# Weight preparation of the masked hex-convolution kernel: tap gathering for all three filters placed on the Scalar engine, with the start-up order of Scalar and Pool adjusted

A Trainium2 kernel in raw Bass, reviewed for correctness before it was run.

## The reference

~~~python
import numpy as np
import jax
import jax.numpy as jnp
def _softmax(x, axis=-1):
    return jax.nn.softmax(x, axis=axis)
def _gelu(x):
    return jax.nn.gelu(x, approximate=True)
def _silu(x):
    return jax.nn.silu(x)
def _sigmoid(x):
    return jax.nn.sigmoid(x)
def _layernorm(x, axis=-1, eps=1e-5):
    m = jnp.mean(x, axis=axis, keepdims=True)
    v = jnp.var(x, axis=axis, keepdims=True)
    return (x - m) / jnp.sqrt(v + eps)
def _scatter_add(tgt, idx, src, axis=0):
    return tgt.at[idx].add(src)
def _segment_sum(src, seg, n):
    return jax.ops.segment_sum(src, seg, n)
kernel_name = 'mk_conv_preact_d1_conv_nchw64_01a86f'
def setup_inputs(seed: int = 0):
    np.random.seed(seed)
    _w = jnp.asarray
    def _rec_inputs():
        import jax
        import jax.numpy as jnp
        _gk = jax.random.key(seed)
        x = -0.000125 + 0.9999 * jax.random.normal(jax.random.fold_in(_gk, 1), (2048, 64, 16, 16), jnp.float32)
        return x
    x = _rec_inputs()
    def _L0_conv_setup():
        import jax
        import jax.numpy as jnp
        import numpy as np
        DST_R = np.array([1, 1, 2, 3, 4, 4, 6, 7, 8, 10, 11, 12, 14, 14, 15, 16, 17, 17, 16, 15, 14, 14, 12, 10, 8, 6, 4, 4, 3, 2])
        DST_C = np.array([3, 5, 7, 9, 10, 11, 13, 13, 14, 15, 15, 16, 15, 16, 15, 14, 13, 11, 9, 7, 6, 5, 3, 2, 1, 0, 0, 1, 1, 2])
        SRC_R = np.array([13, 13, 14, 15, 16, 16, 6, 7, 8, 10, 11, 12, 2, 2, 3, 4, 5, 5, 4, 3, 2, 2, 12, 10, 8, 6, 16, 16, 15, 14])
        SRC_C = np.array([15, 5, 7, 9, 10, 11, 1, 1, 2, 3, 3, 4, 3, 4, 3, 2, 1, 11, 9, 7, 6, 5, 15, 14, 13, 12, 12, 13, 13, 14])
        _UP = np.zeros((4, 4), np.float32)
        _UP[[0, 0, 1, 2, 2], [0, 1, 1, 1, 2]] = 1
        _LEFT = np.zeros((4, 4), np.float32)
        _LEFT[[1, 2, 2, 2, 3], [1, 0, 1, 2, 1]] = 1
        _RIGHT = np.zeros((4, 4), np.float32)
        _RIGHT[[1, 2, 2, 2, 3], [1, 1, 2, 3, 3]] = 1
        def _out_mask():
            m = np.ones((16, 16), np.float32)
            for i in range(9):
                m[i, 7 + i:16] = 0
            for i in range(7):
                m[9 + i, 0:i + 1] = 0
            m[0, 4:7] = 0
            m[1, 6:8] = 0
            m[2, 8] = 0
            m[3, 9] = 0
            m[6, 12] = 0
            m[7, 13] = 0
            m[8, 14] = 0
            m[9, 14] = 0
            m[10, 14] = 0
            m[11, 15] = 0
            m[13:, 14:] = 0
            m[15, 13] = 0
            m[15, 7:9] = 0
            m[13, 5] = 0
            m[14, 6] = 0
            m[8, 0] = 0
            m[9, 1] = 0
            m[7, 0] = 0
            m[3, 0] = 0
            m[0:3, 0:2] = 0
            m[0, 2] = 0
            return m
        OUT_MASK = _out_mask()
        def _conv(x, w, b):
            y = jax.lax.conv_general_dilated(x, w, window_strides=(2, 2), padding='VALID', dimension_numbers=('NCHW', 'OIHW', 'NCHW'))
            return y + b[None, :, None, None]
        key = jax.random.key(seed)
        ks = jax.random.split(key, 7)
        B, C, O = (2048, 64, 64)
        x = jax.random.normal(ks[0], (B, C, 16, 16), dtype=jnp.float32)
        w_up = jax.random.normal(ks[1], (O, C, 4, 4), dtype=jnp.float32) * 0.05
        b_up = jax.random.normal(ks[2], (O,), dtype=jnp.float32) * 0.05
        w_left = jax.random.normal(ks[3], (O, C, 4, 4), dtype=jnp.float32) * 0.05
        b_left = jax.random.normal(ks[4], (O,), dtype=jnp.float32) * 0.05
        w_right = jax.random.normal(ks[5], (O, C, 4, 4), dtype=jnp.float32) * 0.05
        b_right = jax.random.normal(ks[6], (O,), dtype=jnp.float32) * 0.05
        return {'x': x, 'w_up': w_up, 'b_up': b_up, 'w_left': w_left, 'b_left': b_left, 'w_right': w_right, 'b_right': b_right}
    _L0_conv_all = _L0_conv_setup()
    _L0_conv_in = {k: v for k, v in _L0_conv_all.items() if k in ('w_up', 'b_up', 'w_left', 'b_left', 'w_right', 'b_right', )}
    del _L0_conv_all
    return {
        "x": x,
        "L0_conv_w_up": _L0_conv_in["w_up"],
        "L0_conv_b_up": _L0_conv_in["b_up"],
        "L0_conv_w_left": _L0_conv_in["w_left"],
        "L0_conv_b_left": _L0_conv_in["b_left"],
        "L0_conv_w_right": _L0_conv_in["w_right"],
        "L0_conv_b_right": _L0_conv_in["b_right"],
    }
def reference(x, L0_conv_w_up, L0_conv_b_up, L0_conv_w_left, L0_conv_b_left, L0_conv_w_right, L0_conv_b_right):
    import jax
    import jax.numpy as jnp
    def _L0_conv_ref(x, w_up, b_up, w_left, b_left, w_right, b_right):
        import jax
        import jax.numpy as jnp
        import numpy as np
        DST_R = np.array([1, 1, 2, 3, 4, 4, 6, 7, 8, 10, 11, 12, 14, 14, 15, 16, 17, 17, 16, 15, 14, 14, 12, 10, 8, 6, 4, 4, 3, 2])
        DST_C = np.array([3, 5, 7, 9, 10, 11, 13, 13, 14, 15, 15, 16, 15, 16, 15, 14, 13, 11, 9, 7, 6, 5, 3, 2, 1, 0, 0, 1, 1, 2])
        SRC_R = np.array([13, 13, 14, 15, 16, 16, 6, 7, 8, 10, 11, 12, 2, 2, 3, 4, 5, 5, 4, 3, 2, 2, 12, 10, 8, 6, 16, 16, 15, 14])
        SRC_C = np.array([15, 5, 7, 9, 10, 11, 1, 1, 2, 3, 3, 4, 3, 4, 3, 2, 1, 11, 9, 7, 6, 5, 15, 14, 13, 12, 12, 13, 13, 14])
        _UP = np.zeros((4, 4), np.float32)
        _UP[[0, 0, 1, 2, 2], [0, 1, 1, 1, 2]] = 1
        _LEFT = np.zeros((4, 4), np.float32)
        _LEFT[[1, 2, 2, 2, 3], [1, 0, 1, 2, 1]] = 1
        _RIGHT = np.zeros((4, 4), np.float32)
        _RIGHT[[1, 2, 2, 2, 3], [1, 1, 2, 3, 3]] = 1
        def _out_mask():
            m = np.ones((16, 16), np.float32)
            for i in range(9):
                m[i, 7 + i:16] = 0
            for i in range(7):
                m[9 + i, 0:i + 1] = 0
            m[0, 4:7] = 0
            m[1, 6:8] = 0
            m[2, 8] = 0
            m[3, 9] = 0
            m[6, 12] = 0
            m[7, 13] = 0
            m[8, 14] = 0
            m[9, 14] = 0
            m[10, 14] = 0
            m[11, 15] = 0
            m[13:, 14:] = 0
            m[15, 13] = 0
            m[15, 7:9] = 0
            m[13, 5] = 0
            m[14, 6] = 0
            m[8, 0] = 0
            m[9, 1] = 0
            m[7, 0] = 0
            m[3, 0] = 0
            m[0:3, 0:2] = 0
            m[0, 2] = 0
            return m
        OUT_MASK = _out_mask()
        def _conv(x, w, b):
            y = jax.lax.conv_general_dilated(x, w, window_strides=(2, 2), padding='VALID', dimension_numbers=('NCHW', 'OIHW', 'NCHW'))
            return y + b[None, :, None, None]
        xp = jnp.pad(x, ((0, 0), (0, 0), (1, 1), (1, 1)))
        xp = xp.at[:, :, DST_R, DST_C].set(xp[:, :, SRC_R, SRC_C])
        up = _conv(xp, w_up * jnp.asarray(_UP), b_up)
        left = _conv(xp, w_left * jnp.asarray(_LEFT), b_left)
        right = _conv(xp, w_right * jnp.asarray(_RIGHT), b_right)
        B, O = (up.shape[0], up.shape[1])
        out = jnp.zeros((B, O, 16, 16), x.dtype)
        out = out.at[:, :, 0::2, 0::2].set(up)
        out = out.at[:, :, 1::2, 0::2].set(left)
        out = out.at[:, :, 1::2, 1::2].set(right)
        return out * jnp.asarray(OUT_MASK)
    def _gn(v, G=32, eps=1e-5):
        B_, C_, H_, W_ = v.shape
        g = v.reshape(B_, G, C_ // G, H_, W_)
        m = jnp.mean(g, axis=(2, 3, 4), keepdims=True)
        s = jnp.var(g, axis=(2, 3, 4), keepdims=True)
        return ((g - m) / jnp.sqrt(s + eps)).reshape(v.shape)
    def _ln_c(v, eps=1e-6):
        m = jnp.mean(v, axis=1, keepdims=True)
        s = jnp.var(v, axis=1, keepdims=True)
        return (v - m) / jnp.sqrt(s + eps)
    def _ln_t(v, eps=1e-5):
        m = jnp.mean(v, axis=-1, keepdims=True)
        s = jnp.var(v, axis=-1, keepdims=True)
        return (v - m) / jnp.sqrt(s + eps)
    def _to_tokens(v):
        B_, C_, H_, W_ = v.shape
        return v.reshape(B_, C_, H_ * W_).transpose(0, 2, 1)
    def _from_tokens(t, like):
        B_, C_, H_, W_ = like.shape
        return t.transpose(0, 2, 1).reshape(B_, C_, H_, W_)
    x = x + _L0_conv_ref(_gn(x), L0_conv_w_up, L0_conv_b_up, L0_conv_w_left, L0_conv_b_left, L0_conv_w_right, L0_conv_b_right)
    return x
_drawn_inputs = setup_inputs
def setup_inputs(seed=0):
    import zlib
    import numpy as np
    out = dict(_drawn_inputs(seed))
    spreads = {}
    factors = {'L0_conv_b_up': 3.672, 'L0_conv_b_left': 3.646, 'L0_conv_b_right': 3.064}
    for name, (base, spread) in spreads.items():
        noise = np.random.default_rng([zlib.crc32(name.encode()), seed]).standard_normal(out[name].shape)
        drawn = base * np.exp(spread * noise) if base else spread * noise
        out[name] = jnp.asarray(drawn.astype(out[name].dtype))
    for name, factor in factors.items():
        out[name] = (out[name] * factor).astype(out[name].dtype)
    return out
~~~

## The kernel before

This version failed with a data race:

~~~text
RaceCondition: Serialization hazard (Pool instruction with Q7 core 4 reading SBUF partitions 64-79 then Pool instruction with Q7 core 0 reading SBUF partitions 64-79): the earlier instruction is Pool instruction #9 and engine Pool is only synchronized with Pool instructions through #8 when the current instruction issues; two Q7 cores both reading, or both writing, the same 16 SBUF partitions at the same time can corrupt data and hang the Pool engine (seen on trn2 hardware). Make the Pool engine wait for the earlier instruction's completion before it issues the current one.
Earlier instruction:
I-4907 :  PL TensorScalarAffineSelect out=[dt.float32@ident_set:[[64, 128], [1, 64]]] in=[R[Pool_val_1065353216_4908], dt.float32@ident_set:[[64, 128], [1, 64]]] base=-64 pattern=[[-1, 64]] channel_multiplier=1 compare_op=AluOpType.not_equal fill_value=nan  update:S[identity]++1
Current instruction:
I-4920 :  PL TensorCopy wait:S[w_loaded1]>=16 out=[dt.float32@tn1_set+315392:[[4896, 64], [1, 64]]] in=[dt.float32@tn1_set+313349:[[4896, 64], [16, 64]]] 
~~~

~~~python
from contextlib import ExitStack
import concourse.bass as bass
import numpy as np
from concourse import mybir
F32 = mybir.dt.float32
F16 = mybir.dt.float16
ALU = mybir.AluOpType
ACT = mybir.ActivationFunctionType
AX = mybir.AxisListType
P = 128
B, C, HW = 2048, 64, 16
PIX = HW * HW
G = 16
NCHUNK = B // (2 * G)
SLOTS = 8
LAG = 2
GD = 8
GD0 = 10
EPS = 1e-5
GROUP = 2 * PIX
TP = 18
T_PAIR = 17 * TP
def t_at(r, c):
    return TP * (r - 1) + c
UP, LEFT, RIGHT = range(3)
TAPS = [
    [(0, 0), (0, 1), (1, 1), (2, 1), (2, 2)],
    [(1, 1), (2, 0), (2, 1), (2, 2), (3, 1)],
    [(1, 1), (2, 1), (2, 2), (2, 3), (3, 3)],
]
OUT_AT = [(0, 0), (1, 0), (1, 1)]
NT = 5
NTAP = 3 * NT
BANKS = [
    [(UP, 2, 0, 3, 2, 1, 6), (UP, 3, 0, 2, 2, 1, 6)],
    [(LEFT, 2, 0, 2, 2, 1, 6), (LEFT, 3, 1, 2, 2, 1, 6), (LEFT, 1, 1, 2, 5, 2, 4)],
    [(RIGHT, 3, 0, 2, 2, 1, 6), (RIGHT, 2, 0, 1, 2, 1, 6), (RIGHT, 1, 0, 2, 5, 3, 4)],
    [(RIGHT, 4, 1, 1, 2, 1, 7), (RIGHT, 0, 1, 2, 7, 3, 2), (UP, 1, 1, 2, 6, 3, 3), (LEFT, 0, 1, 2, 7, 4, 2)],
]
CROSSED = (False, True, False, True)
NB = len(BANKS)
BANK_COLS = [sum(r[3] * r[6] for r in rects) * G for rects in BANKS]
BANK_AT = [sum(BANK_COLS[:j]) for j in range(NB)]
QUARTER = G // 4
WRAPS = [
    (t_at(1, 3), t_at(13, 15), [(13 * TP + 13, -11 * TP - 11, 2), (TP - 1, TP - 1, 4)]),
    (t_at(1, 5), t_at(13, 5), [(13 * TP, -11 * TP, 2), (TP + 2, TP + 2, 4)]),
    (t_at(6, 0), t_at(6, 12), [(13, -11, 2), (2 * TP + 1, 2 * TP + 1, 4)]),
    (t_at(4, 1), t_at(16, 13), [(10 * TP + 5, -14 * TP - 7, 2), (9, -3, 2)]),
    (t_at(7, 13), t_at(7, 1), [(4 * TP + 2, 4 * TP + 2, 2)]),
]
PREP_BANKS = 2 * NB
W_AT = ((0, 0), (C, 0), (0, 1))
STAT_OPS = 9
def view(tensor, at, dims, first=0, parts=P):
    full = tensor[:, ]
    row = full.ap[0][0]
    return bass.AP(full.tensor, full.offset + first * row + at, [[row, parts]] + [list(d) for d in dims])
def hex_conv(nc, x, w_up, b_up, w_left, b_left, w_right, b_right, out):
    ctx = ExitStack()
    with ctx:
        def sb(name, shape, dt):
            return ctx.enter_context(nc.sbuf_tensor(name, shape, dt))
        def sem(name):
            return ctx.enter_context(nc.semaphore(name))
        x_dram = x.rearrange("(n g h) c r q -> n (h c) g (r q)", g=G, h=2)
        out_dram = out.rearrange("(n g h) c r q -> n (h c) g (r q)", g=G, h=2)
        xs = sb("xs", [P, SLOTS, G * PIX], F32)
        tn = [sb(f"tn{b}", [P, G * T_PAIR], F32) for b in range(2)]
        wts = sb("wts", [P, NTAP, C], F32)
        res = sb("res", [P, sum(BANK_COLS)], F32)
        ident = sb("ident", [P, C], F32)
        blank = sb("blank", [P, P], F16)
        bias = sb("bias", [P, 3], F32)
        stats = sb("stats", [P, 2, G, 3], F32)
        mate = sb("mate", [P, G, 3], F32)
        gap = sb("gap", [P, G], F32)
        gap2 = sb("gap2", [P, G], F32)
        msum = sb("msum", [P, G], F32)
        m2 = sb("m2", [P, G], F32)
        var = sb("var", [P, G], F32)
        std = sb("std", [P, G], F32)
        warm = sb("warm", [C, 1], F32)
        small = sb("small", [P, 3, G], F32)
        rstd = sb("rstd", [P, G], F32)
        nmr = sb("nmr", [P, G], F32)
        psum = [ctx.enter_context(nc.psum_tensor(f"bank{j}", [P, 512], F32)) for j in range(2 * NB)]
        def w_raw(t):
            at = C * 16 * W_AT[t][1]
            return tn[1][W_AT[t][0]:W_AT[t][0] + C, at:at + C * 16]
        def w_used(t, n):
            at = 2 * C * 16 + C * (NT * W_AT[t][1] + n)
            return tn[1][W_AT[t][0]:W_AT[t][0] + C, at:at + C]
        loaded = [sem(f"loaded{s}") for s in range(SLOTS)]
        stored = [sem(f"stored{s}") for s in range(SLOTS)]
        w_loaded = [sem(f"w_loaded{t}") for t in range(3)]
        b_loaded = sem("b_loaded")
        quarter = [sem(f"quarter{n}") for n in range(3)]
        cleared = sem("cleared")
        identity = sem("identity")
        edges_clear = sem("edges_clear")
        taps_used = [sem(f"taps_used{t}") for t in range(3)]
        bn_done = sem("bn_done")
        stat_step = sem("stat_step")
        var_ready = sem("var_ready")
        std_ready = sem("std_ready")
        norm_ready = sem("norm_ready")
        t_dve = sem("t_dve")
        t_act = sem("t_act")
        t_ready = sem("t_ready")
        turned = [sem(f"turned{t}") for t in range(3)]
        bank_full = [sem(f"bank_full{j}") for j in range(NB)]
        bank_empty = sem("bank_empty")
        bank_added = sem("bank_added")
        def t_image(b, g):
            return view(tn[b], g * T_PAIR + t_at(1, 1), [(TP, HW), (1, HW)])
        def wait_t_free(engine, k):
            if k == 0:
                engine.wait_ge(cleared, 3)
            elif k == 1:
                engine.wait_ge(edges_clear, 1)
            else:
                for j in (2, 3):
                    engine.wait_ge(bank_full[j], 2 * (k - 1))
        def x_image(s, g):
            return xs[:, s, g * PIX:(g + 1) * PIX].rearrange("p (r q) -> p r q", q=HW)
        def gather_taps(copy, t):
            raw = w_raw(t).rearrange("p (c k) -> p c k", k=16)
            for n, (a, b) in enumerate(TAPS[t]):
                last = copy(w_used(t, n), raw[:, :, 4 * a + b])
            return last
        block = ctx.enter_context(nc.Block())
        @block.sync
        def _(sp):
            def load(k):
                s = k % SLOTS
                sp.dma_start(xs[:, s, :].rearrange("p (g q) -> p g q", g=G), x_dram[k]).then_inc(loaded[s], 16)
            def store(k):
                s = k % SLOTS
                sp.wait_ge(bank_added, NB * (k + 1))
                sp.dma_start(out_dram[k], xs[:, s, :].rearrange("p (g q) -> p g q", g=G)).then_inc(stored[s], 16)
            for n in range(4):
                pairs = slice(QUARTER * n, QUARTER * (n + 1))
                sp.dma_start(xs[:, 0, :].rearrange("p (g q) -> p g q", g=G)[:, pairs],
                             x_dram[0][:, pairs]).then_inc(quarter[n] if n < 3 else loaded[0], 16)
            for t, w in enumerate((w_up, w_left, w_right)):
                sp.dma_start(w_raw(t), w.rearrange("o c a b -> o (c a b)")).then_inc(w_loaded[t], 16)
            load(1)
            load(2)
            for t, b in enumerate((b_up, b_left, b_right)):
                for h in range(2):
                    sp.dma_start(bias[C * h:C * h + C, t:t + 1],
                                 b.rearrange("(o a) -> o a", a=1)).then_inc(b_loaded, 16)
            for k in range(3, SLOTS):
                load(k)
            for k in range(NCHUNK - 1):
                store(k)
                if 0 < k < NCHUNK - SLOTS + 1:
                    sp.wait_ge(stored[(k - 1) % SLOTS], 16 * ((k - 1) // SLOTS + 1))
                    load(k + SLOTS - 1)
            for half in range(2):
                pairs = slice(G // 2 * half, G // 2 * (half + 1))
                sp.wait_ge(bank_added, NB * (NCHUNK + half))
                sp.dma_start(out_dram[NCHUNK - 1][:, pairs],
                             xs[:, SLOTS - 1, :].rearrange("p (g q) -> p g q", g=G)[:, pairs]
                             ).then_inc(stored[SLOTS - 1], 16)
            for s in range(SLOTS):
                sp.wait_ge(stored[s], 16 * (NCHUNK // SLOTS + (s == SLOTS - 1)))
        @block.vector
        def _(dve):
            def bn(k, u0, u1):
                if k >= NCHUNK:
                    return
                s = k % SLOTS
                if u0 == 0 and k:
                    dve.wait_ge(loaded[s], 16 * (k // SLOTS + 1))
                for u in range(u0, u1):
                    both = view(xs, (s * G + 2 * u) * PIX, [(1, PIX), (PIX, 2)])
                    last = nc.vector.bn_stats(stats[:, k % 2, 2 * u:2 * u + 2].rearrange("p g a -> p (g a)"), both)
                if u1 == G // 2:
                    last.then_inc(bn_done, 1)
            def moments(k, ahead):
                done = STAT_OPS * k
                own = stats[:, k % 2]
                nc.vector.stream_shuffle(mate[:].rearrange("p g a -> p (g a)"), own.rearrange("p g a -> p (g a)"),
                                         [p ^ 1 for p in range(32)]).then_inc(stat_step, 1)
                bn(ahead, 0, 1)
                dve.wait_ge(stat_step, done + 1)
                nc.vector.tensor_tensor(gap[:], own[:, :, 1], mate[:, :, 1], ALU.subtract).then_inc(stat_step, 1)
                nc.vector.tensor_tensor(m2[:], own[:, :, 2], mate[:, :, 2], ALU.add).then_inc(stat_step, 1)
                nc.vector.tensor_tensor(msum[:], own[:, :, 1], mate[:, :, 1], ALU.add).then_inc(stat_step, 1)
                dve.wait_ge(stat_step, done + 2)
                nc.vector.scalar_tensor_tensor(gap2[:], gap[:], float(PIX // 2), gap[:],
                                               op0=ALU.mult, op1=ALU.mult).then_inc(stat_step, 1)
                bn(ahead, 1, 2)
                dve.wait_ge(stat_step, done + 5)
                nc.vector.scalar_tensor_tensor(var[:], gap2[:], EPS * GROUP, m2[:],
                                               op0=ALU.add, op1=ALU.add).then_inc(var_ready, 1)
                bn(ahead, 2, 4)
            def norms(k, ahead):
                done = STAT_OPS * k + 5
                dve.wait_ge(std_ready, k + 1)
                nc.vector.reciprocal(small[:, 0], std[:]).then_inc(stat_step, 1)
                bn(ahead, 4, 5)
                dve.wait_ge(stat_step, done + 1)
                nc.vector.scalar_tensor_tensor(small[:, 1], var[:], -0.5 / GROUP, small[:, 0],
                                               op0=ALU.mult, op1=ALU.mult).then_inc(stat_step, 1)
                bn(ahead, 5, 6)
                dve.wait_ge(stat_step, done + 2)
                nc.vector.tensor_tensor(small[:, 2], small[:, 1], small[:, 0], ALU.mult).then_inc(stat_step, 1)
                bn(ahead, 6, 7)
                dve.wait_ge(stat_step, done + 3)
                nc.vector.scalar_tensor_tensor(rstd[:], small[:, 2], 1.5, small[:, 0],
                                               op0=ALU.add, op1=ALU.mult).then_inc(stat_step, 1)
                bn(ahead, 7, 8)
                dve.wait_ge(stat_step, done + 4)
                nc.vector.scalar_tensor_tensor(nmr[:], msum[:], -0.5, rstd[:],
                                               op0=ALU.mult, op1=ALU.mult).then_inc(norm_ready, 1)
            def t_pairs(b, s, g0, g1):
                for g in range(g0, g1):
                    last = nc.vector.tensor_scalar(t_image(b, g), x_image(s, g), rstd[:, g:g + 1], nmr[:, g:g + 1],
                                                   ALU.mult, ALU.add)
                return last
            def normalise(k, pairs=GD):
                dve.wait_ge(norm_ready, k + 1)
                wait_t_free(dve, k)
                t_pairs(k % 2, k % SLOTS, 0, pairs).then_inc(t_dve, 1)
            for n in range(4):
                if n < 3:
                    dve.wait_ge(quarter[n], 16)
                else:
                    dve.wait_ge(loaded[0], 16)
                bn(0, QUARTER // 2 * n, QUARTER // 2 * (n + 1))
            dve.wait_ge(bn_done, 1)
            moments(0, NCHUNK)
            norms(0, NCHUNK)
            normalise(0, GD0)
            bn(1, 0, G // 2)
            dve.wait_ge(bn_done, 2)
            for k in range(1, NCHUNK):
                moments(k, k + 1)
                norms(k, k + 1)
                normalise(k)
                if k + 1 < NCHUNK:
                    dve.wait_ge(bn_done, k + 2)
        @block.scalar
        def _(act):
            def root(k):
                act.wait_ge(var_ready, k + 1)
                nc.scalar.activation(std[:], var[:], ACT.Sqrt, scale=1.0 / GROUP).then_inc(std_ready, 1)
            def normalise(k, g0):
                act.wait_ge(norm_ready, k + 1)
                wait_t_free(act, k)
                for g in range(g0, G):
                    last = nc.scalar.activation(t_image(k % 2, g), x_image(k % SLOTS, g), ACT.Identity,
                                                bias=nmr[:, g:g + 1], scale=rstd[:, g:g + 1])
                last.then_inc(t_act, 1)
            def unload_weights(t):
                act.wait_ge(turned[t], 1)
                return nc.scalar.copy(wts[:, NT * t:NT * (t + 1), :],
                                      psum[t][:, 0:NT * C].rearrange("p (n o) -> p n o", o=C))
            def evacuate(k, b, j, pairs=G):
                act.wait_ge(bank_full[j], 2 * (k + 1))
                if k:
                    act.wait_ge(bank_added, NB * (k - 1) + j + 1)
                at = 0
                for n, rect in enumerate(BANKS[j]):
                    if n and rect[0] == BANKS[j][n - 1][0]:
                        continue
                    cols = sum(q[3] * q[6] * pairs for q in BANKS[j][n:] if q[0] == rect[0])
                    for to, frm in (((0, C), (C, 0)) if CROSSED[j] else ((None, None),)):
                        onto = slice(0, P) if to is None else slice(to, to + C)
                        banks = slice(0, P) if to is None else slice(frm, frm + C)
                        last = nc.scalar.activation(res[onto, BANK_AT[j] + at:BANK_AT[j] + at + cols],
                                                    psum[NB * b + j][banks, at:at + cols], ACT.Identity,
                                                    bias=bias[onto, rect[0]:rect[0] + 1])
                    at += cols
                last.then_inc(bank_empty, 1)
            act.wait_ge(identity, 1)
            nc.scalar.activation(warm[:], ident[0:C, 0:1], ACT.Sqrt)
            root(0)
            act.wait_ge(w_loaded[RIGHT], 16)
            gather_taps(nc.scalar.copy, RIGHT).then_inc(taps_used[RIGHT], 1)
            normalise(0, GD0)
            for t in range(2):
                unload_weights(t)
            unload_weights(RIGHT).then_inc(bank_empty, PREP_BANKS)
            root(1)
            normalise(1, GD)
            act.wait_ge(b_loaded, 16 * 6)
            for k in range(LAG, NCHUNK):
                root(k)
                for j in range(NB):
                    evacuate(k - LAG, k % 2, j)
                normalise(k, GD)
            for k in range(NCHUNK - LAG, NCHUNK + 1):
                for j in range(NB):
                    evacuate(k, k % 2, j, G if k < NCHUNK - 1 else G // 2)
        @block.gpsimd
        def _(pool):
            nc.gpsimd.memset(blank[:].bitcast(F32), 0.0)
            nc.gpsimd.memset(ident[:], 0.0).then_inc(cleared, 1)
            pool.wait_ge(cleared, 1)
            nc.gpsimd.affine_select(out=ident[:], in_=ident[:], compare_op=ALU.not_equal, fill=1.0,
                                    base=0, pattern=[[-1, C]], channel_multiplier=1).then_inc(cleared, 1)
            pool.wait_ge(cleared, 2)
            nc.gpsimd.affine_select(out=ident[:], in_=ident[:], compare_op=ALU.not_equal, fill=1.0,
                                    base=-C, pattern=[[-1, C]], channel_multiplier=1).then_inc(identity, 1)
            def clear_edges(t):
                nc.gpsimd.memset(view(t, t_at(1, 17), [(T_PAIR, G), (TP, HW), (1, 2)]), 0.0)
                nc.gpsimd.memset(view(t, t_at(1, 0), [(T_PAIR, G), (1, 1)]), 0.0)
                return nc.gpsimd.memset(view(t, t_at(17, 1), [(T_PAIR, G), (1, TP - 1)]), 0.0)
            clear_edges(tn[0]).then_inc(cleared, 1)
            for t in (UP, LEFT):
                pool.wait_ge(w_loaded[t], 16)
                gather_taps(nc.gpsimd.tensor_copy, t).then_inc(taps_used[t], 1)
            for t in range(3):
                pool.wait_ge(turned[t], 1)
            clear_edges(tn[1]).then_inc(edges_clear, 1)
            def add(k, s, j, g0=0, pairs=G):
                pool.wait_ge(bank_empty, PREP_BANKS + NB * k + j + 1)
                at = BANK_AT[j]
                for t, r0, c0, rows, dr, dc, w in BANKS[j]:
                    x0 = (s * G + g0) * PIX + HW * (2 * r0 + OUT_AT[t][0]) + 2 * c0 + OUT_AT[t][1]
                    xstep = 2 * HW * dr + 2 * dc
                    onto = view(xs, x0, [(PIX, pairs), (xstep, rows), (2, w)])
                    last = nc.gpsimd.tensor_tensor(onto, view(res, at, [(rows * w, pairs), (w, rows), (1, w)]),
                                                   onto, ALU.add)
                    at += rows * w * pairs
                last.then_inc(bank_added, 1)
            def wrap(k):
                b = k % 2
                pool.wait_ge(t_dve, k + 1)
                pool.wait_ge(t_act, k + 1)
                for dst, src, dims in WRAPS:
                    last = nc.gpsimd.tensor_copy(view(tn[b], dst, [(T_PAIR, G)] + [(d, n) for d, _, n in dims]),
                                                 view(tn[b], src, [(T_PAIR, G)] + [(d, n) for _, d, n in dims]))
                last.then_inc(t_ready, 1)
            for k in range(NCHUNK):
                if k >= LAG:
                    for j in range(NB):
                        add(k - LAG, (k - LAG) % SLOTS, j)
                wrap(k)
            for j in range(NB):
                add(NCHUNK - LAG, (NCHUNK - LAG) % SLOTS, j)
            for half in range(2):
                for j in range(NB):
                    add(NCHUNK - 1 + half, SLOTS - 1, j, G // 2 * half, G // 2)
        @block.tensor
        def _(pe):
            pe.wait_ge(identity, 1)
            for t in range(3):
                rows = slice(W_AT[t][0], W_AT[t][0] + C)
                pe.wait_ge(taps_used[t], 1)
                for n in range(NT):
                    for to in (0, C):
                        last = nc.tensor.matmul(psum[t][to:to + C, n * C:(n + 1) * C], w_used(t, n), ident[rows, :],
                                                start=True, stop=True, skip_group_check=True)
                last.then_inc(turned[t], 1)
            pe.wait_ge(bank_empty, PREP_BANKS)
            def taps(b, rect, tap, g0, pairs, first):
                t, r0, c0, rows, dr, dc, w = rect
                r, c = 2 * r0 + tap[0], 2 * c0 + tap[1]
                return view(tn[b], g0 * T_PAIR + t_at(r, c),
                            [(T_PAIR, pairs), (2 * TP * dr + 2 * dc, rows), (2, w)], first, C)
            def bank_taps(b, bank, j, g0, pairs):
                at = 0
                for q, rect in enumerate(BANKS[j]):
                    cols = rect[3] * rect[6] * pairs
                    for n, tap in enumerate(TAPS[rect[0]]):
                        yield cols
                        for first in (0, C):
                            to = C - first if CROSSED[j] else first
                            last = nc.tensor.matmul(
                                psum[bank + j][to:to + C, at:at + cols],
                                wts[first:first + C, NT * rect[0] + n, :],
                                taps(b, rect, tap, g0, pairs, first), start=(q == 0 and n == 0),
                                stop=(n == NT - 1), skip_group_check=True)
                            if q == len(BANKS[j]) - 1 and n == NT - 1:
                                last.then_inc(bank_full[j], 1)
                    at += cols
                yield 0
            def gate(j):
                nc.tensor.matmul(psum[j][:, BANK_COLS[j % NB]:BANK_COLS[j % NB] + 2], blank[:], blank[:, 0:2],
                                 start=True, stop=True, skip_group_check=True)
            def convolve(k, b, bank=None, g0=0, pairs=G):
                bank = NB * (b if bank is None else bank)
                for js in ((0, 1), (2, 3)):
                    pe.wait_ge(bank_empty, NB * k + js[1] + 1)
                    gate(bank + js[0])
                    work = [bank_taps(b, bank, j, g0, pairs) for j in js]
                    spent = [0, 0]
                    cols = [next(w) for w in work]
                    while any(cols):
                        n = min((m for m in range(2) if cols[m]), key=lambda m: spent[m])
                        spent[n] += cols[n]
                        cols[n] = next(work[n])
            with pe.Fori(0, NCHUNK // 2 - 1) as i:
                for b in range(2):
                    pe.wait_ge(t_ready, 2 * i + b + 1)
                    convolve(2 * i + b, b)
            pe.wait_ge(t_ready, NCHUNK - 1)
            convolve(NCHUNK - 2, 0)
            pe.wait_ge(t_ready, NCHUNK)
            for half in range(2):
                convolve(NCHUNK - 1 + half, 1, 1 - half, G // 2 * half, G // 2)
_INS = ["x", "L0_conv_w_up", "L0_conv_b_up", "L0_conv_w_left", "L0_conv_b_left", "L0_conv_w_right", "L0_conv_b_right"]
def kernel(**inputs):
    import concourse.bacc as _bacc
    from concourse.bass_utils import run_bass_kernel_spmd as _run
    nc = _bacc.Bacc("TRN2", target_bir_lowering=False, num_devices=1,
                     dynamic_dma_scratch_size=4096)
    arrays, args = {}, []
    for name in _INS:
        a = np.ascontiguousarray(inputs[name])
        arrays[f"in_{name}"] = a
        args.append(nc.dram_tensor(f"in_{name}", a.shape, mybir.dt.from_np(a.dtype), kind="ExternalInput").ap())
    shape = arrays["in_x"].shape
    out = nc.dram_tensor("out_0", shape, F32, kind="ExternalOutput").ap()
    hex_conv(nc, *args, out)
    r = _run(nc, [arrays], core_ids=[0])
    return r.results[0]["out_0"]
~~~

## The change

The kernel normalises each two-channel group, fills the wrap-around border, runs three five-tap stride-2 convolutions as fp32 matmuls on two 64-row halves, and adds the masked result to x. At start-up the raw filters land in the not yet used `tn[1]`, the five live taps of each are gathered into dense blocks, and TensorE transposes them against `ident`. This version lets the Scalar engine gather all three filters before `root(0)`. Pool then only issues instructions that span all 128 partitions from partition 0, so each Q7 core stays on its own 16 partitions.

~~~diff
--- before.py
+++ after.py
@@ -123,12 +123,12 @@
                 for j in (2, 3):
                     engine.wait_ge(bank_full[j], 2 * (k - 1))
         def x_image(s, g):
             return xs[:, s, g * PIX:(g + 1) * PIX].rearrange("p (r q) -> p r q", q=HW)
-        def gather_taps(copy, t):
+        def gather_taps(t):
             raw = w_raw(t).rearrange("p (c k) -> p c k", k=16)
             for n, (a, b) in enumerate(TAPS[t]):
-                last = copy(w_used(t, n), raw[:, :, 4 * a + b])
+                last = nc.scalar.copy(w_used(t, n), raw[:, :, 4 * a + b])
             return last
         block = ctx.enter_context(nc.Block())
         @block.sync
         def _(sp):
@@ -277,11 +277,12 @@
                     at += cols
                 last.then_inc(bank_empty, 1)
             act.wait_ge(identity, 1)
             nc.scalar.activation(warm[:], ident[0:C, 0:1], ACT.Sqrt)
+            for t in range(3):
+                act.wait_ge(w_loaded[t], 16)
+                gather_taps(t).then_inc(taps_used[t], 1)
             root(0)
-            act.wait_ge(w_loaded[RIGHT], 16)
-            gather_taps(nc.scalar.copy, RIGHT).then_inc(taps_used[RIGHT], 1)
             normalise(0, GD0)
             for t in range(2):
                 unload_weights(t)
             unload_weights(RIGHT).then_inc(bank_empty, PREP_BANKS)
@@ -310,11 +311,8 @@
                 nc.gpsimd.memset(view(t, t_at(1, 17), [(T_PAIR, G), (TP, HW), (1, 2)]), 0.0)
                 nc.gpsimd.memset(view(t, t_at(1, 0), [(T_PAIR, G), (1, 1)]), 0.0)
                 return nc.gpsimd.memset(view(t, t_at(17, 1), [(T_PAIR, G), (1, TP - 1)]), 0.0)
             clear_edges(tn[0]).then_inc(cleared, 1)
-            for t in (UP, LEFT):
-                pool.wait_ge(w_loaded[t], 16)
-                gather_taps(nc.gpsimd.tensor_copy, t).then_inc(taps_used[t], 1)
             for t in range(3):
                 pool.wait_ge(turned[t], 1)
             clear_edges(tn[1]).then_inc(edges_clear, 1)
             def add(k, s, j, g0=0, pairs=G):
~~~

## The check

The check is the build for the chip, then a run in the instruction-level simulator with its race detector on. The run must end, and the outputs must be finite and agree with the reference within bounds. The ways it can end:

A. it passes
B. a data race: two accesses to the same memory (SBUF, PSUM or DRAM) that nothing orders, a PSUM bank conflict among them
C. a semaphore race: a wait that different increments can meet, or an increment or clear that is not ordered with a wait and can change what the wait sees
D. deadlock or hang: instructions wait on each other for ever, whether the build finds the cycle, the simulator stops, or the run times out
E. NaN or inf turns up in an output or on the way
F. wrong values: finite, but they differ from the reference by more than the check allows
G. a read of memory that was never written or still holds another tile's data, or an access out of bounds
H. the build refuses the kernel: no space, an operand or instruction that the hardware rules do not allow, or a check of the builder such as low-precision accumulation
I. the chip stops the program with an error

## The review, before the run

**The reported hazard.** The failing Pool copy handled LEFT, whose `W_AT` entry is `(C, 0)`. It started at partition 64, so core 0 read partitions 64-79 while core 4 could still be reading them for the second `affine_select`. Every remaining Pool instruction covers 128 partitions from 0: the `blank` and `ident` memsets, both selects, `clear_edges`, `add` and `wrap` (`first=0, parts=P`). No second instance is left.

**`tn[1]` as weight scratch.**
- Raw UP and LEFT use columns 0-1023 of partitions 0-63 and 64-127. Raw RIGHT uses columns 1024-2047 of partitions 0-63.
- Gathered blocks start at column 2048, and RIGHT's at 2368. All are disjoint, and 2688 is below the row length of 4896.
- DMA to Scalar is ordered by `act.wait_ge(w_loaded[t], 16)`, and Scalar to PE by `taps_used[t]` on the fifth copy.
- PE to Pool is ordered by the three `turned[t]` waits before `clear_edges(tn[1])`. These also cover Scalar's raw reads, because PE waited on `taps_used`. DVE and Scalar then wait for `edges_clear`.

**Start-up deadlock.** Scalar needs `identity` (Pool, which waits only on its own `cleared`) and `w_loaded` (SP, issued with no wait before it). `root(0)` then needs `var_ready`, which needs only the quarter loads. DVE waits in `norms(0)` for `std_ready`. Pool waits for `turned`, which needs Scalar's copies and PE. There is no cycle. `cleared` reaches 3 without any weight work.

**PSUM.**
- `unload_weights` reads banks 0-2 after `turned[t]`. PE starts convolving after `bank_empty >= 8`, raised by the last unload.
- Chunk k needs `4k + j + 1`, which is 8 plus the evacuations through chunk k-2, the last user of that bank set.
- Columns per bank are 480, 512, 416 and 336. The gate writes only banks 0 and 2 of a set, at columns 480-481 and 416-417.
- The taps have one `start` per bank half, and later rectangles use fresh columns. That fits the `has_written` rule on the Trainium skill's PSUM page: the bits clear per bank and quadrant, and a clear bit means overwrite.
- Crossed and straight banks each take a given quadrant from a single row tile.

**Counts over all trips.**
- `bank_full[j]` rises by 2 per pass over 65 passes, and the last evacuation waits for 130.
- `stat_step` rises by 9 per chunk, matching `STAT_OPS`.
- `bank_added` ends at 260, and the last store waits for `4 * 65`.
- `stored[7]` ends at 144, with seven whole stores and two halves; the final wait asks for 16 * 9.
- PE's loop covers chunks 0-61, then 62, then two halves on bank sets 1 and 0. `evacuate` with `k % 2` at 63 and 64 matches.

**Reuse.**
- `tn[b]` is rewritten after `bank_full[2]` and `bank_full[3]` reach `2 * (k - 1)`, so chunk k-2 has been read. PE waited on `t_ready`, so Pool's wrap reads are covered too.
- `rstd` and `nmr` are rewritten only after `std_ready` k+1. Scalar raises it after `normalise(k-1)`, and the reordering keeps that.
- `res` is protected by `bank_added`. An `xs` slot is protected by `stored` before its reload.

**Values.**
- The five `WRAPS` entries expand to exactly the 30 DST/SRC pairs, and no source is also a destination.
- The rectangles reproduce the mask row by row; row 9 RIGHT, for example, gives c = 1..7.
- The three `clear_edges` memsets cover column 0, column 17 and row 17, so no unwritten cell is read.
- `var` combines the two M2 values with 128·gap² and 512·eps. One Newton step corrects the Sqrt table error, which the Trainium skill's ScalarE page warns about.

**Space.** About 183 KB per partition is used, which fits.

**Least trusted.** The earlier run stopped during weight preparation, so that report does not vouch for anything later. The `then_inc(bank_empty, PREP_BANKS)` step of 8 and PE's register-valued waits inside `Fori` deserve the least trust. Both are consistent on paper, and each semaphore has one incrementing engine, or a total that needs every DMA.

Chances: A 0.82, B 0.07, C 0.02, D 0.02, E 0.01, F 0.03, G 0.01, H 0.01, I 0.01.

Forecast: A

## The result

The version passed the check.

## Why

**The two runs decide the main point.** The earlier version stopped on two Pool instructions: the second `affine_select` and a `tensor_copy` that waits on `w_loaded1`. That copy's output offset is 315392 = 64 · 4896 + 2048, which is partition 64, the LEFT block. Q7 core 0 took partitions 64-79 there, while core 4 took them in the select. The change moves the UP and LEFT gathers to the Scalar engine, reorders Scalar's start-up, and alters nothing else, and the result passes.

**Pool geometry.** Every Pool instruction left starts at partition 0 and spans 128: the `blank` and `ident` memsets, the two selects, `clear_edges`, `wrap` and `add`. The last three go through `view` with its defaults `first=0, parts=P`. Core k therefore stays on partitions 16k to 16k+15. Leaving LEFT on Pool behind only a wait on `identity` would, by reading, have left the `clear_edges(tn[0])` memsets, issued between the select and that copy, unordered with it. Core 4 writes partitions 64-79 there, and core 0 writes them in the LEFT copy (not run).

**`tn[1]` as scratch.**
- DMA to Scalar is ordered by `act.wait_ge(w_loaded[t], 16)`.
- Scalar to PE is ordered by `taps_used[t]`, raised by the fifth copy.
- PE to Pool is ordered by `pool.wait_ge(turned[t], 1)` for all three filters before `clear_edges(tn[1])`.
- `edges_clear` then releases chunk 1's normalisation on DVE and Scalar.

Dropping the wait on `turned[RIGHT]`, the last that PE raises, would let the memsets overwrite a filter that Scalar or PE may still need (not run).

**Start-up order.** Scalar now waits for all three weight DMAs before `root(0)`. SP issues them with no wait in front. DVE's wait on `std_ready` sits behind `root(0)`, and nothing Scalar needs before `root(0)` depends on DVE beyond `var_ready`. Gathering after `normalise(0, GD0)` would also be free of a cycle, since the normalisation of chunk 0 asks of Pool only `cleared` at 3 (not run).

**PSUM hand-over.** `unload_weights(RIGHT).then_inc(bank_empty, PREP_BANKS)` sets `bank_empty` to 8 once Scalar has read banks 0 to 2. From chunk 2 on, PE's wait of `NB * k + js[1] + 1` equals 8 plus 4(k − 2) plus `js[1] + 1`, so it asks exactly for the evacuations of chunk k − 2. A step smaller than 8 would leave PE waiting for ever at `pe.wait_ge(bank_empty, PREP_BANKS)`, because Scalar's next evacuation needs `bank_full` from PE (not run).

**Bank columns.** The banks use 480, 512, 416 and 336 columns. `gate` is called for `js[0]` only, so it writes columns 480-481 and 416-417. For bank 1 of a set it would begin at column 512, past the end (not run).

**Tail.** `bank_full[j]` reaches 130, `bank_added` 260 and `stored[7]` 144, matching the last waits on each.

**Not settled.** The pass vouches for the whole, not for each argument one by one. It does not show how close the outputs are to the bounds, whether a Pool wait would also have cured the hazard, or what the longer path before `root(0)` costs in time.

## On a chip

No chip run is shown. The Q7 hazard is described as seen on trn2 hardware by the tool message, and the code no longer contains the geometry that triggered it. The real Sqrt table's error, which one Newton step in `norms` reduces, and the true timing remain open; the first rests on the ScalarE skill page and the code, the second on nothing shown.

## The review in hindsight

The forecast was right. The step that decided it was the check of every remaining Pool instruction: "Every remaining Pool instruction covers 128 partitions from 0". It did not stop at the reported pair, and so excluded a second report of the same kind.

The second decisive step was the walk of the new order on Scalar. It showed that `identity` and `w_loaded` do not depend on DVE or on the weight path, so placing three gathers before `root(0)` cannot close a cycle.

One small gap: the LEFT copies on Scalar start at partition 64, and PE's row tile for LEFT uses `ident[rows, :]` at the same start. The review did not spell this out; the second `affine_select` with `base=-C` fills those rows, so the conclusion stands. The places it trusted least, the step of 8 and the register-valued waits, were outside the change and held.

## What to carry to other kernels

When a Pool instruction starts at a partition other than 0, work out which Q7 core serves which 16 partitions, and compare with every earlier Pool instruction not yet waited for, and with the Pool instructions that follow it; two reads already count as a hazard. When such work moves to another engine, follow its semaphores again: who now raises them, and what that engine waits for before it gets there. A run that stops early says nothing of the code after the stop, so count the later semaphores to their final values.
